# A change to a kernel

A Trainium2 kernel in raw Bass. Each change is traced through the code before it is run; then its result is given, and at the end why.

## The kernel

This version passes the check below. Parts that the changes do not touch are left out, as marked.

~~~python
# ... lines 1 to 3 stand in the diff
ALU = mybir.AluOpType
ACT = mybir.ActivationFunctionType
F32 = mybir.dt.float32
BF16 = mybir.dt.bfloat16
I32 = mybir.dt.int32
AX_X = mybir.AxisListType.X
ds = bass.ds
P = 128
UNROLL = 4
# ... lines 13 to 15 left out
BY_PE = tuple(UNROLL - n for n in EARLY)
SUM_BANKS = 2
RUN = 5
DEEP = 4
def build_gnn(nc, x, src, dst, edge_type, edge_weight, rel, msg_w, msg_b, upd_w, upd_b, gate_w, gate_b, out):
    N, C = x.shape
    H = C // 2
    E = src.shape[0]
    R = rel.shape[0]
    NB = -(-N // P)
    NBX = NB + 1
# ... lines 27 to 33 stand in the diff
    RT = max(d for d in range(1, P + 1) if R % d == 0)
    RK = R // RT
    W0 = H + 2
    W1 = C + 2
# ... lines 38 to 42 left out
    HALF = EC // 2
# ... lines 44 to 48 left out
    CB = C // B4
    BN = max(d for d in range(1, 2 * UNROLL) if NB % d == 0)
    BATCHES = NB // BN
# ... lines 52 to 57 left out
    rec_dram = nc.dram_tensor("edge_records", [E + P, 4], F32).ap()
# ... lines 59 to 61 left out
    x_halves = x.rearrange("n (h c) -> (n h) c", h=2)
    with ExitStack() as ctx:
        def sb(name, shape, dt):
            return ctx.enter_context(nc.sbuf_tensor(name, shape, dt))
        def sem(name):
            return ctx.enter_context(nc.semaphore(name))
        bank = [ctx.enter_context(nc.psum_tensor(f"bank{k}", [P, 512], F32)) for k in range(8)]
        nodes = sb("nodes", [P, NBX * C], F32)
        acc0 = sb("acc0", [P, NBX * W0], F32)
        acc1 = sb("acc1", [P, NBX * W1], F32)
# ... lines 72 to 80 stand in the diff
        assert R - R // 2 <= 256 and R // 2 <= 256
        iota_free = sb("iota_free", [P, P], F32)
        iota_part = sb("iota_part", [P, 1], F32)
        iota_type = sb("iota_type", [P, RK], F32)
        ident = sb("ident", [P, P], F32)
# ... lines 86 to 88 left out
        later = sb("later", [P, P], F32)
# ... lines 90 to 94 left out
        upd_t = sb("upd_t", [P, 2 * C], F32)
        both_t = sb("both_t", [P, 2 * C], F32)
# ... lines 97 to 121 left out
        work_a, work_b, work_c, pos = (acc1[0:ER, k * EC:(k + 1) * EC] for k in range(9, 13))
        src_block_bf = acc0[0:ER, 0:EC].bitcast(BF16)[:, 0:EC]
        src_shift = acc0[0:ER, 2 * EC:3 * EC].bitcast(I32)
        RUN_AT = 8 * EC + 1024
# ... lines 126 to 134 stand in the diff
        iota_t = acc1[:, 13 * EC:13 * EC + T]
        assert 13 * EC + T <= NBX * W1
        w_nat = sb("w_nat", [P, 4 * C], F32)
        gate_bb = sb("gate_bb", [P, 1], F32)
        gate_z = sb("gate_z", [P, RK], F32)
        gate = sb("gate", [P, RK], F32)
        bias_col = sb("bias_col", [P, 2], F32)
# ... lines 142 to 148 stand in the diff
                    + [ring[:, m * UNROLL * W0:(m + 1) * UNROLL * W0] for m in range(2)])
        run_rows = [ring[:, RING_USED + q * RUN * W0:RING_USED + (q + 1) * RUN * W0] for q in range(2)]
        RING_USED += 2 * RUN * W0
        gate_wb, bias_raw = (ring[:, RING_USED + k * C:RING_USED + (k + 1) * C] for k in range(2))
# ... lines 153 to 161 left out
        weight = [sb(f"weight{q}", [P, UNROLL], F32) for q in range(2)]
# ... lines 163 to 165 left out
        gather_idx = [sb(f"gather_idx{q}", [P, UNROLL], I32) for q in range(2)]
# ... lines 167 to 175 left out
        type_bank_forward, type_bank_backward = bank[5], bank[6][:, W1:W1 + P]
# ... lines 177 to 183 left out
        assert RK <= UNROLL and RUN * P <= UNROLL * W1
        rel_sb, rel_out = product[0][:, 0:RK * C], product[1][:, 0:RK * W1]
        rel_rest = product[0][0:RT, 0:RK * W1]
# ... lines 187 to 192 stand in the diff
        src_sum = acc1[:, 0:NBX * W0]
        h_rows = product
# ... lines 195 to 201 left out
        under_root = [sb(f"under_root{q}", [P, 2 * BN], F32) for q in range(2)]
        roots = [sb(f"roots{q}", [P, 2 * BN], F32) for q in range(2)]
        rroots = [sb(f"rroots{q}", [P, 2 * BN], F32) for q in range(2)]
# ... lines 205 to 218 left out
        y1 = [ring[:, q * BN * C:(q + 1) * BN * C] for q in range(2)] + [acc0[:, 2 * BN * C:3 * BN * C]]
# ... lines 220 to 259 left out
        acc0_zero = sem("acc0_zero")
        src_sum_zero = sem("src_sum_zero")
        run_sel = sem("run_sel")
        run_counted = sem("run_counted")
        src_counted = sem("src_counted")
# ... lines 265 to 277 left out
        gate_lin = sem("gate_lin")
# ... lines 279 to 285 left out
        early_copied = sem("early_copied")
        early_onehot_ready = sem("early_onehot_ready")
        early_rows_done = sem("early_rows_done")
# ... lines 289 to 305 left out
        onehot_turned_done = sem("onehot_turned_done")
        onehot_turned_copied = sem("onehot_turned_copied")
# ... lines 308 to 314 stand in the diff
        summed = sem("summed")
        acc0_added = sem("acc0_added")
# ... lines 317 to 322 left out
        y_ready = sem("y_ready")
        stats_ready = sem("stats_ready")
        var_ready = sem("var_ready")
        eps_added = sem("eps_added")
        roots_ready = sem("roots_ready")
        rroots_ready = sem("rroots_ready")
# ... lines 329 to 341 left out
        acc1_zero = sem("acc1_zero")
# ... lines 343 to 356 left out
        staged_ready = sem("staged_ready")
        turned_done = sem("turned_done")
# ... lines 359 to 370 stand in the diff
            return ap.rearrange("(b p) c -> p b c", p=P)[:, ds(first, n), 0:width]
        def tiles(ap, n):
            return ap.rearrange("p (s c) -> p s c", s=n)
        def columns(engine, table, first, n, most):
            _, values = nc.values_load_multi_w_load_instructions(
                table[0:1, ds(first, n)], engines=(engine,), min_val=0, max_val=most,
                skip_runtime_bounds_check_because="the tables hold only what most allows")
            return values
        STORES = 2 if IN_BACKWARD[0] else 1
        assert all((b > 0) == (STORES == 2) for b in IN_BACKWARD)
        GATHERED = 16 * UNROLL
        block = ctx.enter_context(nc.Block())
        @block.sync
        def _(sp):
# ... lines 385 to 399 left out
            for m, w in enumerate((msg_w, upd_w)):
                for o, line in enumerate(blocks(w)):
                    for c, piece in enumerate(line):
                        p0, c0 = (o % 2) * CB, (2 * m + o // 2) * C + c * CB
                        sp.dma_start(w_nat[p0:p0 + CB, c0:c0 + CB], piece).then_inc(weights_in, 16)
            sp.dma_start(bias_raw[:, :], upd_b.rearrange("(a b) c -> a (b c)", a=1).broadcast_to([P, C])
                         ).then_inc(weights_in, 16)
            sp.dma_start(bias_col[:, :], msg_b.rearrange("(k b) c -> (b c) k", k=2), allow_slow_non_contiguous=True).then_inc(weights_in, 16)
# ... lines 408 to 414 stand in the diff
                        sp.dma_start(records[:, ds(i * (8 * UNROLL) + 4 * (q * UNROLL + s), 4)],
# ... lines 416 to 421 stand in the diff
                             ).then_inc(run_in[q], 16)
            sp.wait_ge(run_tables_ready, 1)
            for m in range(DEEP):
                sp.wait_ge(rows_stored[m], 16 * UNROLL * ROUNDS)
            load_run(0, 0)
            load_run(0, 1)
            with sp.Fori(1, PAIRS) as i:
# ... lines 429 to 434 stand in the diff
                    sp.dma_start(blocks_of(h_dram, W1, g * BN + first, end - first),
                                 tiles(h_rows[h][:, 0:(end - first) * W1], end - first)).then_inc(h_stored[h], 16)
            with sp.Fori(0, BATCHES) as g:
                store_h(g)
            for q in range(2):
                sp.wait_ge(early_rows_stored[q], 16 * PAIRS * STORES)
# ... lines 441 to 458 left out
        def _(pool):
# ... lines 460 to 506 left out
            for k in range(2):
                pool.wait_ge(rel_split, k + 1)
                pool.tensor_tensor(rel_rest, (rel_rest if k else rel_out[0:RT, :]), rel_part[k],
                                   ALU.subtract).then_inc(rel_rest_ready, 1)
            pool.wait_ge(ones_set, 6)
            def scatter_rows(n, m):
# ... lines 513 to 515 left out
                pool.sem_inc(wait_holder, 1)
                for s in range(UNROLL):
                    pool.indirect_dma_start(row_dram, bass.IndirectOffsetOnAxis(ap=scatter_idx[m][:, s:s + 1], axis=0),
                                            out_rows[m][:, s * W0:(s + 1) * W0], None).then_inc(rows_stored[m], 16)
# ... lines 520 to 538 stand in the diff
                for q in range(2):
                    n = i * 2 + (q + 1)
                    pool.wait_ge(idx1_ready, n)
                    pool.wait_ge(product_ready, n)
                    pool.sem_inc(wait_holder, 1)
# ... lines 544 to 548 left out
        def _(act):
# ... lines 550 to 573 left out
            act.copy(tiles(rel_out[0:RT, :], RK)[:, :, C:C + 1].rearrange("p k a -> p (k a)"), gate[0:RT, :]).then_inc(gated, 1)
            act.wait_ge(gated, RK + 1)
            act.copy(rel_part[0], rel_out[0:RT, :]).then_inc(rel_split, 1)
            act.wait_ge(tables_spread, 1)
            for k in range(2):
                act.copy(tile_base[:, k * (T // 2):(k + 1) * (T // 2)], bank[4 + 2 * k][:, 0:T // 2]).then_inc(tile_base_ready, 1)
            for k in range(1, 3):
                act.wait_ge(rel_rest_ready, k)
                act.copy(rel_part[k], rel_rest).then_inc(rel_split, 1)
# ... lines 583 to 592 stand in the diff
                act.wait_ge(rows_ready, i * 2 + (q + 1))
                act.copy(weight[q][:, :], rec_col(i, q, 2)).then_inc(weight_ready, 1)
            def type_column(i, q, e, first, num):
                act.wait_ge(early_spread, e)
                act.activation(type_col[q][:, 0:num], rec_col(i, q, 3)[:, first:first + num], ACT.Copy, scale=1.0,
                               bias=-float(R // 2)).then_inc(early_col_ready, 1)
            def copy_early_types(spread, e, num):
                act.wait_ge(early_spread, e + 2)
                act.wait_ge(early_onehot_ready, e)
                act.copy(types_early[:, 0:num * P], spread[:, 0:num * P]).then_inc(early_copied, 1)
# ... lines 603 to 622 left out
            def weigh_rows(k, m, peel=False):
# ... lines 624 to 628 left out
                for s in range(UNROLL):
                    scaled = act.mul(out_rows[m][:, s * W0:s * W0 + H], row_out_bank[q][:, s * P:s * P + H],
                                     weight[q][:, s:s + 1])
                scaled.then_inc(rows_ready, 1)
            def forward(k, m, peel=False, last=False):
                q = m % 2
                n = k * DEEP + (m + 1)
                following = not (last and m == DEEP - 1)
                if following:
                    columns0(k * (DEEP // 2) + (m + 1) // 2, 1 - q)
                    type_column(k * (DEEP // 2) + (m + 1) // 2, 1 - q, n + 1, 0, IN_FORWARD[1 - q])
                if m:
                    keep_forward(k, m - 1, peel)
                elif not peel:
                    keep_forward(k - 1, DEEP - 1)
                if following:
                    copy_turned_onehot(n + 1, 1 - q)
# ... lines 646 to 657 stand in the diff
            for m in range(DEEP):
                forward(0, m, peel=True)
# ... lines 660 to 674 stand in the diff
                for o, c in ((0, 3), (1, 2), (2, 3)):
                    p0, c0 = (o % 2) * CB, (2 * m + o // 2) * C + c * CB
                    act.mul(w_nat[p0:p0 + CB, c0:c0 + CB], w_nat[p0:p0 + CB, c0:c0 + CB], -1.0).then_inc(negated, 1)
# ... lines 678 to 682 left out
            def keep_backward(i, q):
                keep_early_rows(row_bank_backward, kept_backward, i * 2 + q, q, i * 2 + (q + 1 + G), i + PAIRS,
# ... lines 685 to 700 stand in the diff
                    elif not first:
                        keep_backward(i - 1, 1)
                    if q == 0:
                        early_backward(i, 1)
# ... lines 705 to 710 stand in the diff
                backward(0, q, first=True)
            with act.Fori(1, PAIRS - 1) as i:
# ... lines 713 to 719 left out
            act.activation(root_dst[:, :], deg_dst[:, :], ACT.Sqrt).then_inc(root_dst_ready, 1)
# ... lines 721 to 771 left out
            def stage_node(b):
                act.activation(x1_staged, nodes[:, ds(b * C, C)], ACT.Identity, scale=x1_scale[:, ds(b, 1)],
                               bias=x1_shift[:, ds(b, 1)]).then_inc(x1_staged_ready, 1)
# ... lines 775 to 789 left out
            def stage(b):
                act.copy(staged[b % 2], acc1[:, b * W1:b * W1 + C]).then_inc(staged_ready, 1)
            def copy_turned(b):
# ... lines 793 to 800 stand in the diff
                    act.wait_ge(coef_ready, BATCHES + g + 1)
                    if g >= 2:
                        act.wait_ge(out_stored[q], g // 2 * 16)
                y = act.activation(y_out[q][:, j * C:(j + 1) * C], y1[g % 3][:, j * C:(j + 1) * C], ACT.Identity,
                                   scale=rroots[q][:, j:j + 1], bias=shift[q][:, j:j + 1])
# ... lines 806 to 824 left out
        def _(dve):
            count = [0]
            def link(ins):
                count[0] += 1
                ins.then_inc(prep, 1)
                dve.wait_ge(prep, count[0])
# ... lines 831 to 857 left out
            for b in range(NB):
# ... lines 859 to 869 left out
                if b == CHECK_AT + 2:
                    dve.wait_ge(disorder_summed, 1)
                    link(dve.tensor_copy(cum[0:1, NBX + 1:NBX + 3], bank[5][0:1, 0:2]))
                    dve.tensor_scalar(disorder[:, :], cum[0:1, NBX + 1:NBX + 2], cum[0:1, NBX + 2:NBX + 3], float(E), ALU.add,
# ... lines 874 to 896 stand in the diff
                count_mask(src_block_bf, b, NB + b)
            dve.wait_ge(tables_spread, 1)
            TH = T // 2
            off_f = acc1[0:1, 11 * EC:11 * EC + T]
# ... lines 901 to 904 left out
            dve.tensor_scalar(tile_offset[:, :], off_f, float(E), None, ALU.min).then_inc(tables_ready, 1)
# ... lines 906 to 950 left out
            def keys(i, q):
# ... lines 952 to 959 left out
                dve.tensor_scalar(src_block[:, :], src_int[q][:, :], P.bit_length() - 1, None,
                                  ALU.arith_shift_right).then_inc(src_block_ready, 1)
# ... lines 962 to 964 left out
                dve.scalar_tensor_tensor(out=valid[q][:, :], in0=local, scalar=float(P), in1=not_neg[:, :],
                                         op0=ALU.is_lt, op1=ALU.mult).then_inc(valid_ready, 1)
                dve.wait_ge(src_block_ready, n)
                dve.wait_ge(valid_ready, n)
                dve.scalar_tensor_tensor(out=block_rel[:, :], in0=src_block[:, :], scalar=float(NB), in1=valid[q][:, :],
                                         op0=ALU.subtract, op1=ALU.mult).then_inc(block_rel_ready, 1)
            def source_blocks(q, n):
# ... lines 972 to 977 stand in the diff
                    dve.wait_ge(rows_stored[m], k * (16 * UNROLL))
                dve.scalar_tensor_tensor(out=tiles(out_rows[m], UNROLL)[:, :, H + 1], in0=field(i, q, 1), scalar=FAR,
                                         in1=valid[q][:, :], op0=ALU.subtract, op1=ALU.mult).then_inc(key_ready, 1)
            def positions(m, n):
                q = m % 2
                dve.wait_ge(ranked, n)
                dve.tensor_tensor(ranked_sb[:, :], rank_bank[:, 0:UNROLL * NBX], block_onehot[q][:, :],
                                  ALU.mult).then_inc(ranked_copied, 1)
                dve.wait_ge(ranked_copied, n)
                dve.tensor_reduce(position[:, :], tiles(ranked_sb[:, :], UNROLL), AX_X, ALU.add).then_inc(position_ready, 1)
# ... lines 988 to 996 left out
            def forward(k, m, last=False, peel=False):
                n, q = k * DEEP + (m + 1), m % 2
                following = not (last and m == DEEP - 1)
                if following:
                    keys(k * (DEEP // 2) + (m + 1) // 2, 1 - q)
                positions(m, n)
                if following:
                    source_blocks(1 - q, n + 1)
                    source_keys(k + (m + 1) // DEEP, (m + 1) % DEEP, peel=peel and m < DEEP - 1)
                    early_onehots(1 - q, n + 1, IN_FORWARD[1 - q])
# ... lines 1007 to 1024 left out
            def run_tables():
# ... lines 1026 to 1030 left out
                dve.tensor_scalar(run_offset[:, :], run_f, float(E), None, ALU.min).then_inc(run_tables_ready, 1)
                dve.tensor_scalar(tiles(sum_col, G)[:, :, 0:UNROLL], tiles(tile_base[0:1, :], G), float(W0) / P, None,
                                  ALU.mult).then_inc(run_tables_ready, 1)
                dve.tensor_scalar(tiles(sum_col, G)[:, :, UNROLL], run_base[0:1, :], FAR, float(W0) / P, ALU.add,
                                  ALU.mult).then_inc(run_tables_ready, 1)
            keys(0, 0)
            source_blocks(0, 1)
            source_keys(0, 0, peel=True)
            early_onehots(0, 1, IN_FORWARD[0])
            run_lengths()
            forward(0, 0, peel=True)
# ... lines 1042 to 1047 stand in the diff
                for m in range(DEEP):
                    forward(k, m)
            for m in range(DEEP):
# ... lines 1051 to 1074 left out
            def backward(i, q, last=False):
                n = i * 2 + (q + 1)
                following = None if last and q else (i, 1) if q == 0 else (i + 1, 0)
                cols = columns(mybir.EngineType.DVE, sum_col, i * (2 * UNROLL + 2) + q * (UNROLL + 1), UNROLL + 1, NB * W0)
# ... lines 1079 to 1121 left out
            def mean_and_var(y, q, n, under, stats_sem, var_sem, eps_sem):
                for j in range(BN):
                    bn = dve.bn_stats(stats[:, 6 * j:6 * j + 6], y[:, j * C:(j + 1) * C])
                bn.then_inc(stats_sem, 1)
                dve.wait_ge(stats_sem, n)
                dve.sem_inc(wait_holder, 1)
                for j in range(BN):
                    bn = dve.bn_aggr(mean_var[q][:, 2 * j:2 * j + 2], stats[:, 6 * j:6 * j + 6])
                bn.then_inc(var_sem, 1)
# ... lines 1131 to 1136 stand in the diff
                                             scalar=rdeg_dst[:, b:b + 1], in1=nodes[:, b * C + H:(b + 1) * C],
                                             op0=ALU.mult, op1=ALU.add)
                    y = dve.scalar_tensor_tensor(out=nodes[:, b * C:b * C + H], in0=src_sum[:, b * W0:b * W0 + H],
                                                 scalar=rdeg_src[:, b:b + 1], in1=nodes[:, b * C:b * C + H],
                                                 op0=ALU.mult, op1=ALU.add)
                y.then_inc(y_ready, 1)
            def spread0(g):
# ... lines 1144 to 1146 left out
                dve.wait_ge(y_ready, g + 1)
# ... lines 1148 to 1193 left out
            def products(i, q):
# ... lines 1195 to 1202 left out
                for t in range(BY_PE[q]):
                    here = slice((EARLY[q] + t) * W1, (EARLY[q] + t) * W1 + C + 1)
                    dve.wait_ge(rel_rows_ready, i * sum(BY_PE) + (q * BY_PE[0] + t + 1))
                    dve.tensor_tensor(product[q][:, here], hg[q][:, here], row_bank[q][t][:, 0:C + 1],
                                      ALU.mult).then_inc(tile_product_ready if t < BY_PE[q] - 1 else product_ready, 1)
            def add_sums1(i, q, cols, which):
                n = i * 2 + (q + 1)
                for s in which:
# ... lines 1211 to 1213 left out
                    dve.tensor_tensor(here, here, bank[s % SUM_BANKS][:, 0:C + 1], ALU.add).then_inc(acc1_added, 1)
            dve.sem_inc(product_ready, 2)
            dve.sem_inc(acc1_added, UNROLL)
            type_onehots(0, 1)
            type_onehots(1, 2)
            onehots(0, 0)
            dve.wait_ge(early_rows_done, 2 * G + 2)
            dve.memset(acc1[:, NBX * W0:], 0.0).then_inc(acc1_zero, 1)
            dve.wait_ge(acc1_zero, 2)
            dve.wait_ge(tables_ready, 3)
            def keep_update(b):
                here = nodes[:, ds(b * C, C)]
                dve.wait_ge(x1_linear_done, b + 1)
                dve.tensor_tensor(here, update_bank[:, C:2 * C], upd_bias[:, :], ALU.add).then_inc(nodes_ready, 1)
            def edges1(i, last=False, update=False):
                for q in range(2):
                    cols = columns(mybir.EngineType.DVE, acc1_col, i * (2 * UNROLL) + q * UNROLL, UNROLL, NB * W1)
# ... lines 1231 to 1243 left out
            with dve.Fori(NB, PAIRS - 1) as i:
                edges1(i)
# ... lines 1246 to 1254 stand in the diff
                if g >= 3:
                    dve.wait_ge(out_built, g - 2)
                for j in range(BN):
# ... lines 1258 to 1260 left out
                    dve.scalar_tensor_tensor(out=agg_part[p], in0=msg_bias[:, :], scalar=acc1[:, b * W1 + C:b * W1 + C + 1],
                                             in1=linear_bank[j][:, 0:C], op0=ALU.mult, op1=ALU.add).then_inc(agg_ready, 1)
                    dve.wait_ge(agg_ready, b + (BN + 1))
                    y = dve.scalar_tensor_tensor(out=y1[g % 3][:, j * C:(j + 1) * C], in0=agg_part[p],
                                                 scalar=dst_scale[:, b:b + 1], in1=nodes[:, b * C:(b + 1) * C],
# ... lines 1266 to 1276 stand in the diff
            dve.sem_inc(agg_ready, BN)
# ... lines 1278 to 1286 stand in the diff
                                      mean_var[q][:, 2 * j:2 * j + 1], rroots[q][:, j:j + 1], ALU.subtract, ALU.mult)
            y.then_inc(out_built, 1)
        @block.tensor
        def _(pe):
            def count_edges(into, b, index):
                pe.wait_ge(mask_ready, index + 1)
                for half in range(2):
                    mm = pe.matmul(into[0:NBX, 0:HALF], pick[0:ER, NBX - b:2 * NBX - b],
                                   mask[index % MASKS][:, half * HALF:(half + 1) * HALF], start=(b == 0 and half == 0),
                                   stop=(b == NB - 1 and half == 1))
                mm.then_inc(mask_counted, 1)
            pe.wait_ge(pick_ready, 3)
            for b in range(NB):
                count_edges(bank[0], b, b)
                if b == CHECK_AT:
                    pe.wait_ge(const_done, 7)
# ... lines 1303 to 1319 stand in the diff
            pe.wait_ge(bucket_ready, 1)
            pe.matmul(bank[3][0:ER, 0:NBX], later[0:ER, 0:ER], bucket[0:ER, :], start=True, stop=False)
            pe.matmul(bank[3][0:ER, 0:NBX], ones[0:ER, 0:ER], cum[0:ER, 0:NBX], start=False,
# ... lines 1323 to 1326 left out
            pe.wait_ge(src_counted, 1)
# ... lines 1328 to 1334 left out
            def turn_onehots(q, n):
                pe.wait_ge(onehot_ready, n)
                for s in range(UNROLL):
                    mm = pe.transpose(onehot_turned_bank[q][:, s * P:(s + 1) * P], onehot[q][:, s * P:(s + 1) * P],
                                      ident_bf[:, :])
                mm.then_inc(onehot_turned_done, 1)
            def count_blocks(q, own, others):
                here = block_onehot[q]
                mm = pe.matmul(rank_bank[:, 0:UNROLL * NBX], own[:, :], here[:, :], start=False, stop=False,
                               skip_group_check=True)
                for s in range(UNROLL):
                    first, end = others(s)
                    if first < end:
                        mm = pe.matmul(tiles(rank_bank[:, 0:UNROLL * NBX], UNROLL)[:, first:end, :], ones_bf[:, :],
# ... lines 1349 to 1382 left out
            def forward(i, q, last=False, first=False, between=None):
                n = i * 2 + (q + 1)
                cols = columns(mybir.EngineType.PE, node_col, i * (2 * UNROLL) + q * UNROLL, UNROLL, NB * C)
                if not first:
                    remaining_edges(1 - q, n - 1)
                earlier_edges(q, n)
                if not (last and q):
                    turn_onehots(1 - q, n + 1)
                    spread_early_types(type_bank_forward, 1 - q, n + 1, IN_FORWARD[1 - q])
                dst_rows(cols, q, n)
                if between:
                    between()
                early_rows(row_bank_forward, q, n, IN_FORWARD[q])
# ... lines 1396 to 1413 left out
            for i in range(1, DEEP // 2):
                for q in range(2):
                    forward(i, q)
# ... lines 1417 to 1428 stand in the diff
                                   start=True, stop=True)
                mm.then_inc(summed, 1)
            def run_sums(i, q):
# ... lines 1432 to 1434 left out
                for j in range(RUN):
                    mm = pe.matmul(run_bank[q], run_onehot[q][:, j * P:(j + 1) * P], run_rows[q][:, j * W0:j * W0 + H + 1],
                                   start=(j == 0), stop=(j == RUN - 1))
                mm.then_inc(run_summed, 1)
# ... lines 1439 to 1584 left out
~~~

## The check

Each version is built for the chip and then run in the instruction-level simulator with its race detector on. The run must end, and the outputs must be finite and agree with the reference within bounds. A version can fail by a data race, a semaphore race, a deadlock, NaN or inf, wrong values, a read of memory that it has not written, or a refusal by the build. The simulator fills memory that was never written with NaN and refuses most reads of bytes that still belong to an earlier tile.

## Change 1, to the kernel above

~~~diff
--- before.py
+++ after.py
@@ -1,3 +1,4 @@
+import functools
 from contextlib import ExitStack
 import concourse.bass as bass
 from concourse import mybir
@@ -27,7 +28,8 @@
     LAST = N - (NB - 1) * P
     ER = max(d for d in range(1, P + 1) if E % d == 0)
     EC = E // ER
-    T = -(-((E + NB * (P - 1)) // P) // (DEEP * UNROLL)) * DEEP * UNROLL
+    NT = -(-E // P)
+    T = -(-(NT + NB - 1) // (DEEP * UNROLL)) * DEEP * UNROLL
     G = T // UNROLL
     PAIRS = G // 2
     ROUNDS = G // DEEP
@@ -72,9 +74,12 @@
         records = sb("records", [P, T * 4], F32)
         tile_base = sb("tile_base", [P, T], F32)
         tile_offset = acc1[0:1, 13 * EC + T:13 * EC + 2 * T].bitcast(I32)
-        node_col = acc1[0:1, 10 * EC:10 * EC + T].bitcast(I32)
-        sum_col = acc1[0:1, 10 * EC + T:10 * EC + T + (UNROLL + 1) * G].bitcast(I32)
-        assert 13 * EC + 2 * T <= NBX * W1 and 10 * EC + T + (UNROLL + 1) * G <= 13 * EC
+        COL_AT = 10 * EC + G
+        node_col = acc1[0:1, COL_AT:COL_AT + T].bitcast(I32)
+        sum_col = acc1[0:1, COL_AT + T:COL_AT + T + (UNROLL + 1) * G].bitcast(I32)
+        assert 13 * EC + 2 * T <= NBX * W1 and COL_AT + T + (UNROLL + 2) * G <= 13 * EC
+        slot_col = acc1[0:1, COL_AT - T - 8:COL_AT - 8].bitcast(I32)
+        assert COL_AT - T - 8 >= 8 * EC + 1024
         acc1_col = acc0[0:1, 2 * BN_C:2 * BN_C + T].bitcast(I32)
         rel_parts = sb("rel_parts", [P, 3 * RK * W1], BF16)
         rel_part = [rel_parts[0:RT, k * RK * W1:(k + 1) * RK * W1] for k in range(3)]
@@ -126,9 +131,8 @@
         in_run = acc1[0:NBX, RUN_AT:RUN_AT + G]
         run_below = acc1[0:NBX, RUN_AT + G:RUN_AT + G + STEPS]
         run_sel_below = acc1[0:NBX, RUN_AT + G + STEPS:RUN_AT + 2 * G + STEPS]
-        run_f = acc1[0:1, 10 * EC + T + (UNROLL + 1) * G:10 * EC + T + (UNROLL + 2) * G]
+        run_f = acc1[0:1, COL_AT + T + (UNROLL + 1) * G:COL_AT + T + (UNROLL + 2) * G]
         assert 3 * EC <= NBX * W0 <= 8 * EC and RUN_AT + 2 * G + STEPS <= 10 * EC
-        assert 10 * EC + T + (UNROLL + 2) * G <= 13 * EC
         pos_i = work_a.bitcast(I32)
         in_block = acc1[0:NBX, 9 * EC:9 * EC + T // 2].bitcast(BF16)
         below_next = acc1[0:NBX, 11 * EC:11 * EC + T]
@@ -142,7 +146,23 @@
         ring = sb("ring", [P, 2 * UNROLL * W1 * 2], F32)
         hg = [ring[:, q * UNROLL * W1:(q + 1) * UNROLL * W1] for q in range(2)]
         rg = [ring[:, (2 + q) * UNROLL * W1:(3 + q) * UNROLL * W1] for q in range(2)]
-        xg = [ring[:, q * UNROLL * H:(q + 1) * UNROLL * H] for q in range(2)]
+        SLOT_GROUPS = 16
+        SLOTS = SLOT_GROUPS * UNROLL
+        GATHER_GROUPS = -(-NT // UNROLL)
+        assert H == P and SLOTS >= NB - 1 + 3 * UNROLL and GATHER_GROUPS % SLOT_GROUPS == 0
+        SLOT_BLOCK = NB - SLOTS * H // C
+        slots = nodes[:, SLOT_BLOCK * C:NB * C]
+        first_again, second_again = (SLOT_BLOCK, 4 * BN), (4 * BN, NB - 1)
+        assert 2 * BN <= SLOT_BLOCK < 4 * BN < NB - 1
+        packed_idx = acc1[:, 13 * EC:13 * EC + T].bitcast(I32)
+        assert GATHER_GROUPS * UNROLL + SLOTS // 2 <= T
+        slot_idx = sb("slot_idx", [P, SLOTS], I32)
+        CHUNKS = -(-NT // P)
+        CHUNK_TILES = [min(P, NT - c * P) for c in range(CHUNKS)]
+        FIRST_TURNED = 4
+        quarter = NBX * W0 // DEEP
+        chunk_rec = [acc0[:, 2 * quarter + 4 * P * c:2 * quarter + 4 * P * (c + 1)] for c in range(CHUNKS - 1)] + [upd_t]
+        assert 2 * quarter + 4 * P * (CHUNKS - 1) <= NBX * W0 and FIRST_TURNED < CHUNKS <= 2 * FIRST_TURNED
         xs = [ring[:, (2 + q) * UNROLL * W0:(3 + q) * UNROLL * W0] for q in range(2)]
         RING_USED = 4 * UNROLL * W0
         out_rows = ([ring[:, RING_USED + m * UNROLL * W0:RING_USED + (m + 1) * UNROLL * W0] for m in range(2)]
@@ -187,6 +207,9 @@
         rel_kept = acc0[:, HALF:HALF + RK * W1]
         assert HALF + RK * W1 <= 2 * EC
         fold_bank, both_bank, bias_bank = bank[6], bank[4], bank[5]
+        arrived_all = [both_t[0:1, p * C:p * C + G].bitcast(I32) for p in range(2)]
+        arrived_col = [[a.rearrange("p (i q) -> p q i", q=2)[:, q, :] for q in range(2)] for a in arrived_all]
+        assert G <= C and P == 1 << 7 and UNROLL == 4
         kept_forward = [product[q][:, 0:AT_ONCE * W1] for q in range(2)]
         kept_backward = [product[q][:, RUN * P:RUN * P + W1] for q in range(2)]
         assert RUN * P + W1 <= UNROLL * W1
@@ -308,7 +331,12 @@
         rows_done = sem("rows_done")
         rows_ready = sem("rows_ready")
         rows_stored = [sem(f"rows_stored{m}") for m in range(DEEP)]
-        idx_ready = sem("idx_ready")
+        packed_in = sem("packed_in")
+        packed_turned = sem("packed_turned")
+        packed_idx_ready = sem("packed_idx_ready")
+        slot_idx_copied = sem("slot_idx_copied")
+        slots_known = sem("slots_known")
+        x_again = [sem(f"x_again{h}") for h in range(2)]
         x_gathered = [sem(f"x_gathered{q}") for q in range(2)]
         x_scaled = sem("x_scaled")
         onehot0_ready = sem("onehot0_ready")
@@ -359,12 +387,6 @@
         turned_copied = sem("turned_copied")
         linear_done = sem("linear_done")
         agg_ready = sem("agg_ready")
-        y1_ready = sem("y1_ready")
-        stats1_ready = sem("stats1_ready")
-        var1_ready = sem("var1_ready")
-        eps1_added = sem("eps1_added")
-        std_ready = sem("std_ready")
-        rstd_ready = sem("rstd_ready")
         out_built = sem("out_built")
         out_stored = [sem(f"out_stored{q}") for q in range(2)]
         def blocks_of(ap, width, first, n):
@@ -408,7 +430,7 @@
             sp.wait_ge(tables_ready, 1)
             sp.wait_ge(pad_stored, 16)
             sp.wait_ge(rec_written, 16)
-            with sp.Fori(0, PAIRS) as i:
+            def load_records(i):
                 for q in range(2):
                     offsets = columns(mybir.EngineType.SP, tile_offset, i * (2 * UNROLL) + q * UNROLL, UNROLL, E)
                     for s in range(UNROLL):
@@ -416,6 +438,15 @@
                                      rec_dram[ds(offsets[s], P), :]).then_inc(rec_in, 16)
                 sp.wait_ge(rec_in, i * (32 * UNROLL) + 32 * UNROLL)
                 sp.sem_inc(wait_holder, 1)
+            with sp.Fori(0, DEEP) as i:
+                load_records(i)
+            sp.wait_ge(src_counted, 1)
+            sp.wait_ge(gate_lin, RK)
+            for c in range(CHUNKS):
+                sp.dma_start(chunk_rec[c][0:CHUNK_TILES[c], :], rec_dram[c * P * P:(c * P + CHUNK_TILES[c]) * P, :].rearrange(
+                    "(t p) f -> t (p f)", p=P)).then_inc(packed_in, 16)
+            with sp.Fori(DEEP, PAIRS) as i:
+                load_records(i)
             def load_run(i, q):
                 off = sp.value_load(run_offset[0:1, ds(i * 2 + q, 1)], min_val=0, max_val=E)
                 sp.dma_start(run_rows[q], row_dram[ds(off, SPAN), :].rearrange("(p j) c -> p (j c)", j=RUN)
@@ -429,6 +460,11 @@
                 for q in range(2):
                     sp.wait_ge(run_summed, i * 2 + (q + 1))
                     load_run(i, q)
+            sp.wait_ge(x_scaled, G + 3)
+            for h, (first, end) in enumerate((first_again, second_again)):
+                sp.dma_start(tiles(nodes[:, first * C:end * C], end - first), x[first * P:end * P, :].rearrange("(b p) c -> p b c", p=P)
+                             ).then_inc(x_again[h], 16)
+            sp.dma_start(nodes[0:LAST, (NB - 1) * C:NB * C], x[(NB - 1) * P:N, :]).then_inc(x_again[1], 16)
             def store_h(g):
                 for h, (first, end) in enumerate(PIECES):
                     sp.wait_ge(h_built, g * 2 + (h + 1))
@@ -520,19 +556,32 @@
             with pool.Fori(0, ROUNDS) as k:
                 for m in range(DEEP):
                     scatter_rows(k * DEEP + (m + 1), m)
-            for m in range(2, DEEP):
-                pool.wait_ge(rows_stored[m], 16 * UNROLL * ROUNDS)
-            def gather_rows(n, q):
-                pool.wait_ge(idx_ready, n)
-                pool.wait_ge(x_scaled, n)
-                pool.sem_inc(wait_holder, 1)
-                for s in range(UNROLL):
-                    pool.indirect_dma_start(xg[q][:, s * H:(s + 1) * H], None, x_halves,
-                                            bass.IndirectOffsetOnAxis(ap=gather_idx[q][:, s:s + 1], axis=0)
-                                            ).then_inc(x_gathered[q], 16)
-            with pool.Fori(0, PAIRS) as i:
-                for q in range(2):
-                    gather_rows(i * 2 + (q + 1), q)
+            def copy_slot_indices(first, half):
+                pool.tensor_copy(slot_idx[:, half * (SLOTS // 2):(half + 1) * (SLOTS // 2)], packed_idx[:, ds(first, SLOTS // 2)]
+                                 ).then_inc(slot_idx_copied, 1)
+            pool.wait_ge(packed_idx_ready, 3)
+            pool.tensor_copy(slot_idx[:, 0:SLOTS // 2], packed_idx[:, 0:SLOTS // 2]).then_inc(slot_idx_copied, 1)
+            def gather_slots(j, first=False):
+                for k in range(SLOT_GROUPS):
+                    q = k % 2
+                    pool.wait_ge(x_scaled, j * SLOT_GROUPS + (k + 1))
+                    if k >= 2 or not first:
+                        pool.wait_ge(x_gathered[q], j * (SLOT_GROUPS // 2 * GATHERED) + k // 2 * GATHERED)
+                    if k % (SLOT_GROUPS // 2) == 0:
+                        pool.wait_ge(slot_idx_copied, j * 2 + (k // (SLOT_GROUPS // 2) + 1))
+                    if k == 2:
+                        copy_slot_indices(j * SLOTS + SLOTS // 2, 1)
+                    elif k == SLOT_GROUPS // 2 + 2:
+                        copy_slot_indices(j * SLOTS + SLOTS, 0)
+                    else:
+                        pool.sem_inc(wait_holder, 1)
+                    for s in range(k * UNROLL, (k + 1) * UNROLL):
+                        pool.indirect_dma_start(slots[:, s * H:(s + 1) * H], None, x_halves,
+                                                bass.IndirectOffsetOnAxis(ap=slot_idx[:, s:s + 1], axis=0)
+                                                ).then_inc(x_gathered[q], 16)
+            gather_slots(0, first=True)
+            with pool.Fori(1, GATHER_GROUPS // SLOT_GROUPS) as j:
+                gather_slots(j)
             for h in range(2):
                 pool.wait_ge(h_stored[h], 16 * BATCHES)
             with pool.Fori(0, PAIRS) as i:
@@ -583,10 +632,6 @@
             def rec_col(i, q, f):
                 return records[:, ds(i * (8 * UNROLL) + 4 * UNROLL * q, 4 * UNROLL)].rearrange(
                     "p (s f) -> p s f", f=4)[:, :, f]
-            def indices0(i, q, peel=False):
-                if not peel:
-                    act.wait_ge(x_gathered[q], i * (16 * UNROLL))
-                act.activation(gather_idx[q][:, :], rec_col(i, q, 1), ACT.Copy, scale=2.0, bias=1.0).then_inc(idx_ready, 1)
             def columns0(i, q):
                 act.wait_ge(rec_in, i * (32 * UNROLL) + 32 * UNROLL)
                 act.copy(src_int[q][:, :], rec_col(i, q, 1)).then_inc(src_int_ready, 1)
@@ -646,12 +691,10 @@
                     copy_early_types(type_bank_forward, n + 1, IN_FORWARD[1 - q])
                 weigh_rows(k, m, peel)
             act.sem_inc(rows_ready, 2)
-            act.sem_inc(x_scaled, 2)
+            act.sem_inc(x_scaled, 3)
             act.sem_inc(early_copied, 1)
             act.sem_inc(early_rows_kept, 1)
             columns0(0, 0)
-            for q in range(2):
-                indices0(0, q, peel=True)
             type_column(0, 0, 1, 0, IN_FORWARD[0])
             copy_turned_onehot(1, 0)
             copy_early_types(type_bank_forward, 1, IN_FORWARD[0])
@@ -660,15 +703,29 @@
             with act.Fori(1, ROUNDS - 1) as k:
                 for m in range(DEEP):
                     forward(k, m)
-            quarter = NBX * W0 // DEEP
             zero = iota_part[:, 0:1].broadcast_to([P, quarter])
+            def clear(table, m, cleared):
+                act.activation(table[:, m * quarter:(m + 1) * quarter], zero, ACT.Copy, bias=0.0, scale=0.0).then_inc(cleared, 1)
+            def packed_indices(part, first, columns_of_bank):
+                act.wait_ge(packed_turned, part)
+                act.activation(packed_idx[:, first:first + (columns_of_bank.stop - columns_of_bank.start)],
+                               type_bank_forward[:, columns_of_bank], ACT.Copy, scale=2.0, bias=1.0).then_inc(packed_idx_ready, 1)
             act.wait_ge(tables_ready, 2)
             act.wait_ge(rec_written, 16)
             act.wait_ge(src_counted, 1)
             for m in range(DEEP):
                 forward(ROUNDS - 1, m, last=True)
-                act.activation(src_sum[:, m * quarter:(m + 1) * quarter], zero, ACT.Copy, bias=0.0, scale=0.0).then_inc(src_sum_zero, 1)
-                act.activation(acc0[:, m * quarter:(m + 1) * quarter], zero, ACT.Copy, bias=0.0, scale=0.0).then_inc(acc0_zero, 1)
+                clear(src_sum, m, src_sum_zero)
+                if m < 2:
+                    clear(acc0, m, acc0_zero)
+                if m == DEEP - 2:
+                    packed_indices(1, 0, slice(0, FIRST_TURNED * P))
+            rest = NT - FIRST_TURNED * P
+            packed_indices(2, FIRST_TURNED * P, slice(0, rest))
+            if NT < GATHER_GROUPS * UNROLL:
+                packed_indices(2, NT, slice(rest - (GATHER_GROUPS * UNROLL - NT), rest))
+            for m in range(2, DEEP):
+                clear(acc0, m, acc0_zero)
             keep_forward(ROUNDS - 1, DEEP - 1)
             act.wait_ge(weights_in, 16 * (2 * B4 * B4 + 2))
             for m in range(2):
@@ -685,16 +742,19 @@
                                 IN_FORWARD[q], IN_BACKWARD[q])
             def backward(i, q, first=False, last=False):
                 n = i * 2 + (q + 1)
-                act.wait_ge(x_scaled, n)
+                cols = columns(mybir.EngineType.Activation, slot_col, i * (2 * UNROLL) + q * UNROLL, UNROLL, (SLOTS - 1) * H)
+                arrived = [act.value_load(arrived_col[p][q][0:1, ds(i, 1)], min_val=GATHERED,
+                                          max_val=GATHER_GROUPS // 2 * GATHERED) for p in range(2)]
+                act.wait_ge(x_scaled, n + 1)
                 act.copy(weight[q][:, :], rec_col(i, q, 2)).then_inc(weight_ready, 1)
                 act.wait_ge(weight_ready, n + G)
-                act.wait_ge(x_gathered[q], i * (16 * UNROLL) + 16 * UNROLL)
+                for p in range(2):
+                    act.wait_ge(x_gathered[p], arrived[p])
+                    act.sem_inc(wait_holder, 1)
                 act.wait_ge(summed, n)
                 for s in range(UNROLL):
-                    scaled = act.mul(xs[q][:, s * W0:s * W0 + H], xg[q][:, s * H:(s + 1) * H], weight[q][:, s:s + 1])
+                    scaled = act.mul(xs[q][:, s * W0:s * W0 + H], slots[:, ds(cols[s], H)], weight[q][:, s:s + 1])
                 scaled.then_inc(x_scaled, 1)
-                if not last:
-                    indices0(i + 1, q)
                 if STORES == 2:
                     if q:
                         keep_backward(i, 0)
@@ -705,6 +765,7 @@
                     elif not last:
                         early_backward(i + 1, 0)
             act.wait_ge(rows_ready, G + 2)
+            act.wait_ge(slots_known, 5)
             if STORES == 2:
                 early_backward(0, 0)
             for q in range(2):
@@ -793,8 +854,8 @@
                 act.wait_ge(turned_done, b + 1)
                 act.copy(turned[b % 2], turned_bank[:, 0:C]).then_inc(turned_copied, 1)
             def root(g):
-                act.wait_ge(eps1_added, g + 1)
-                act.activation(roots[g % 2][:, 0:BN], under_root[g % 2][:, 0:BN], ACT.Sqrt).then_inc(std_ready, 1)
+                act.wait_ge(eps_added, BATCHES + g + 1)
+                act.activation(roots[g % 2][:, 0:BN], under_root[g % 2][:, 0:BN], ACT.Sqrt).then_inc(roots_ready, 1)
             def normalise1(g, j):
                 q = g % 2
                 if j == 0:
@@ -874,23 +935,23 @@
                                       ALU.min).then_inc(disorder_set, 1)
             dve.wait_ge(mask_counted, NB)
             link(dve.tensor_reduce(starts[0:NBX, 2:3], bank[0][0:NBX, 0:HALF], AX_X, ALU.add))
-            link(dve.tensor_scalar(starts_i[0:NBX, 0:1], starts[0:NBX, 2:3], float(P - 1), None, ALU.add))
-            link(dve.tensor_scalar(starts_i[0:NBX, 1:2], starts_i[0:NBX, 0:1], P.bit_length() - 1, None,
-                                   ALU.arith_shift_right))
-            dve.tensor_copy(starts[0:NBX, 3:4], starts_i[0:NBX, 1:2]).then_inc(starts_done, 1)
-            dve.wait_ge(starts_done, 1)
+            dve.sem_inc(starts_done, 1)
+            dve.wait_ge(starts_summed, 1)
+            link(dve.tensor_scalar(starts_i[0:NBX, 0:1], bank[4][0:NBX, 0:1], 0.0, None, ALU.add))
+            link(dve.scalar_tensor_tensor(out=starts_i[0:NBX, 1:2], in0=bank[4][0:NBX, 0:1], scalar=float(P - 1),
+                                          in1=starts[0:NBX, 2:3], op0=ALU.add, op1=ALU.add))
+            link(dve.tensor_scalar(starts_i[0:NBX, 0:2], starts_i[0:NBX, 0:2], P.bit_length() - 1, None, ALU.arith_shift_right))
+            dve.tensor_tensor(starts[0:NBX, 3:4], starts_i[0:NBX, 1:2], starts_i[0:NBX, 0:1], ALU.subtract).then_inc(starts_done, 1)
+            dve.wait_ge(starts_done, 2)
+            link(dve.tensor_copy(starts[0:NBX, 4:5], starts_i[0:NBX, 0:1]))
             link(dve.scalar_tensor_tensor(out=starts[0:NBX, 1:2], in0=unreached[0:NBX, :], scalar=float(T), in1=starts[0:NBX, 3:4],
                                           op0=ALU.mult, op1=ALU.add))
-            dve.wait_ge(starts_summed, 1)
-            link(dve.tensor_copy(starts[0:NBX, 4:6], bank[4][0:NBX, 0:2]))
-            link(dve.scalar_tensor_tensor(out=starts[0:NBX, 0:1], in0=starts[0:NBX, 5:6], scalar=-float(P), in1=starts[0:NBX, 4:5],
-                                          op0=ALU.mult, op1=ALU.add))
+            dve.wait_ge(starts_summed, 2)
+            link(dve.tensor_copy(starts[0:NBX, 5:6], bank[4][0:NBX, 1:2]))
+            link(dve.tensor_tensor(starts[0:NBX, 0:1], starts[0:NBX, 4:5], starts[0:NBX, 5:6], ALU.subtract))
+            link(dve.tensor_scalar(start_bf[0:NBX, 0:1], starts[0:NBX, 0:1], float(P), None, ALU.mult))
             link(dve.tensor_tensor(starts[0:NBX, 6:7], starts[0:NBX, 5:6], starts[0:NBX, 1:2], ALU.add))
             link(dve.tensor_scalar(below_next, iota_t[0:NBX, :], starts[0:NBX, 6:7], None, ALU.is_lt))
-            for k in range(3):
-                link(dve.tensor_copy(start_bf[0:NBX, k:k + 1], starts[0:NBX, 0:1]))
-                if k < 2:
-                    link(dve.tensor_tensor(starts[0:NBX, 0:1], starts[0:NBX, 0:1], start_bf[0:NBX, k:k + 1], ALU.subtract))
             dve.scalar_tensor_tensor(out=in_block, in0=iota_t[0:NBX, :], scalar=starts[0:NBX, 5:6], in1=below_next,
                                      op0=ALU.is_ge, op1=ALU.mult).then_inc(table_sel, 1)
             for b in range(SRC_FIRST):
@@ -972,6 +1033,15 @@
                 dve.wait_ge(block_rel_ready, n)
                 dve.tensor_tensor(tiles(block_onehot[q][:, :], UNROLL), every(iota_block[:, :]), bcast(block_rel[:, :], NBX),
                                   ALU.is_equal).then_inc(block_onehot_ready, 1)
+            def packed_slots():
+                link(dve.tensor_scalar(slot_col[:, :], tile_offset[:, :], (SLOTS - 1) * P, None, ALU.bitwise_and))
+                last_offset = tiles(tile_offset, G)[:, :, UNROLL - 1]
+                link(dve.tensor_scalar(arrived_all[1], last_offset, float(UNROLL * P), None, ALU.add))
+                for p in range(2):
+                    link(dve.tensor_scalar(arrived_all[p], arrived_all[p] if p else last_offset,
+                                           (2 * UNROLL * P).bit_length() - 1, None, ALU.arith_shift_right))
+                    dve.tensor_scalar(arrived_all[p], arrived_all[p], float(GATHERED), float(GATHERED), ALU.mult,
+                                      ALU.max if p else ALU.add).then_inc(slots_known, 2 + p)
             def source_keys(k, m, peel=False):
                 i, q = k * (DEEP // 2) + m // 2, m % 2
                 if not peel:
@@ -1042,6 +1112,7 @@
             run_selection()
             forward(0, 1, peel=True)
             run_tables()
+            packed_slots()
             for m in range(2, DEEP):
                 forward(0, m, peel=True)
             with dve.Fori(1, ROUNDS - 1) as k:
@@ -1131,6 +1202,10 @@
                 dve.wait_ge(var_sem, n)
                 dve.tensor_scalar(under, pairs_of(mean_var[q], 1), EPS, None, ALU.add).then_inc(eps_sem, 1)
             def residual0(g):
+                if g == 2:
+                    dve.wait_ge(x_again[0], 16)
+                if g == 4:
+                    dve.wait_ge(x_again[1], 32)
                 for j in range(BN):
                     b = g * BN + j
                     dve.scalar_tensor_tensor(out=nodes[:, b * C + H:(b + 1) * C], in0=acc0[:, b * W0:b * W0 + H],
@@ -1246,9 +1321,9 @@
             edges1(PAIRS - 1, last=True)
             def coefficients1(g):
                 q = g % 2
-                dve.wait_ge(std_ready, g + 1)
-                dve.reciprocal(rroots[q][:, 0:BN], roots[q][:, 0:BN]).then_inc(rstd_ready, 1)
-                dve.wait_ge(rstd_ready, g + 1)
+                dve.wait_ge(roots_ready, BATCHES + g + 1)
+                dve.reciprocal(rroots[q][:, 0:BN], roots[q][:, 0:BN]).then_inc(rroots_ready, 1)
+                dve.wait_ge(rroots_ready, BATCHES + g + 1)
                 dve.scalar_tensor_tensor(out=shift[q][:, :], in0=pairs_of(mean_var[q], 0), scalar=-1.0,
                                          in1=rroots[q][:, 0:BN], op0=ALU.mult, op1=ALU.mult).then_inc(coef_ready, 1)
             def residual1(g):
@@ -1266,11 +1341,11 @@
                                                  op0=ALU.mult, op1=ALU.add)
                     if g and j == COEFFICIENTS_AT:
                         coefficients1(g - 1)
-                y.then_inc(y1_ready, 1)
-                dve.wait_ge(y1_ready, g + 1)
+                y.then_inc(y_ready, 1)
+                dve.wait_ge(y_ready, BATCHES + g + 1)
                 if g >= 2:
                     dve.wait_ge(out_built, g - 1)
-                mean_and_var(y1[g % 3], g % 2, g + 1, under_root[g % 2][:, 0:BN], stats1_ready, var1_ready, eps1_added)
+                mean_and_var(y1[g % 3], g % 2, BATCHES + g + 1, under_root[g % 2][:, 0:BN], stats_ready, var_ready, eps_added)
             dve.wait_ge(rel_rows_ready, PAIRS * sum(BY_PE))
             dve.wait_ge(dst_scale_ready, 2)
             dve.wait_ge(nodes_ready, NB)
@@ -1278,9 +1353,9 @@
             for g in range(BATCHES):
                 residual1(g)
             last, q = BATCHES - 1, (BATCHES - 1) % 2
-            dve.wait_ge(std_ready, BATCHES)
-            dve.reciprocal(rroots[q][:, 0:BN], roots[q][:, 0:BN]).then_inc(rstd_ready, 1)
-            dve.wait_ge(rstd_ready, BATCHES)
+            dve.wait_ge(roots_ready, 2 * BATCHES)
+            dve.reciprocal(rroots[q][:, 0:BN], roots[q][:, 0:BN]).then_inc(rroots_ready, 1)
+            dve.wait_ge(rroots_ready, 2 * BATCHES)
             dve.wait_ge(out_stored[q], last // 2 * 16)
             for j in range(BN):
                 y = dve.tensor_scalar(y_out[q][:, j * C:(j + 1) * C], y1[last % 3][:, j * C:(j + 1) * C],
@@ -1303,17 +1378,17 @@
                     pe.wait_ge(disorder_counted, 2)
                     pe.matmul(bank[5][0:1, 0:2], ones[0:ER, 0:1], cum[0:ER, NBX + 1:NBX + 3], start=True,
                               stop=True).then_inc(disorder_summed, 1)
-            pe.wait_ge(starts_done, 1)
-            pe.matmul(bank[4][0:NBX, 0:2], later[0:NBX, 0:NBX], starts[0:NBX, 2:4], start=True,
-                      stop=True).then_inc(starts_summed, 1)
+            for k in range(2):
+                pe.wait_ge(starts_done, k + 1)
+                pe.matmul(bank[4][0:NBX, k:k + 1], later[0:NBX, 0:NBX], starts[0:NBX, 2 + k:3 + k], start=True,
+                          stop=True).then_inc(starts_summed, 1)
             pe.wait_ge(table_sel, 1)
             TH = T // 2
             for k in range(2):
                 pe.matmul(bank[4 + 2 * k][:, 0:TH], start_bf[0:NBX, 3:4].broadcast_to([NBX, P]),
                           in_block[:, k * TH:(k + 1) * TH], start=True, stop=True)
-                for part in range(3):
-                    mm = pe.matmul(bank[5 + 2 * k][0:1, 0:TH], start_bf[0:NBX, part:part + 1],
-                                   in_block[:, k * TH:(k + 1) * TH], start=(part == 0), stop=(part == 2))
+                mm = pe.matmul(bank[5 + 2 * k][0:1, 0:TH], start_bf[0:NBX, 0:1], in_block[:, k * TH:(k + 1) * TH],
+                               start=True, stop=True)
             mm.then_inc(tables_spread, 1)
             for b in range(SRC_FIRST):
                 count_edges(bank[1], b, NB + b)
@@ -1417,12 +1492,23 @@
             with pe.Fori(DEEP // 2, PAIRS - 1) as i:
                 for q in range(2):
                     forward(i, q)
+            def turn_packed(part):
+                if part:
+                    pe.wait_ge(packed_idx_ready, 1)
+                else:
+                    pe.wait_ge(packed_in, 16 * CHUNKS)
+                    pe.wait_ge(early_copied, G + 1)
+                for c in range(part * FIRST_TURNED, CHUNKS if part else FIRST_TURNED):
+                    n, c0 = CHUNK_TILES[c], (c - part * FIRST_TURNED) * P
+                    mm = pe.transpose(type_bank_forward[:, c0:c0 + n], chunk_rec[c][0:n, :].rearrange("t (p f) -> t f p", f=4)[:, 1, :],
+                                      ident[0:n, 0:n])
+                mm.then_inc(packed_turned, 1)
             for q in range(2):
-                forward(PAIRS - 1, q, last=True)
+                forward(PAIRS - 1, q, last=True, between=functools.partial(turn_packed, q))
             def dst_sums(i, q):
                 n = i * 2 + (q + 1)
                 pe.wait_ge(onehot0_ready, n)
-                pe.wait_ge(x_scaled, n + 2)
+                pe.wait_ge(x_scaled, n + 3)
                 pe.wait_ge(acc0_added, n * UNROLL)
                 for s in range(UNROLL):
                     mm = pe.matmul(sum_bank[q][s], onehot_w[q][:, s * P:(s + 1) * P], xs[q][:, s * W0:s * W0 + H + 1],
~~~

### Trace

1. The diff, in order.
 - `functools` is imported; `NT`, `T` now count tiles aligned to 128-edge boundaries.
 - `COL_AT` moves `node_col`, `sum_col`, `run_f`; `slot_col` is new, in acc1.
 - `xg` goes; `slots` lies in `nodes`, `packed_idx` over `iota_t`, `chunk_rec` in acc0 and `upd_t`, `arrived_all` in `both_t`; `slot_idx` is a new buffer.
 - Semaphores: `idx_ready` and the six layer-1 ones go; `packed_*`, `slot_idx_copied`, `slots_known`, `x_again` come.
 - SP splits the record loop, loads chunks, and reloads x.
 - Pool gathers packed groups into 64 slots.
 - ACT drops `indices0`, makes packed indices, moves half the acc0 clears, and waits on loaded counts.
 - DVE gets new start arithmetic, `packed_slots`, waits in `residual0`, and merged layer-1 semaphores.
 - PE makes two start sums, one offset matmul per half, `turn_packed`, and waits `x_scaled` at n+3.

2. Starts. Column 0 of bank 4 holds the exclusive edge sum. DVE forms floor(start/128) and floor((start+count+127)/128); their difference is the tile count. PE writes column 1 only at `starts_done` 2, after DVE's reads of column 0. Its `start=True` clears bits, not data, and column 0 is already used. At most one of the two inputs is PSUM in each instruction.

3. Is a single bf16 `start_bf` exact? The value is (floor tile − padded tile)·128. The difference is at most about NB−1 in size, and the slot assertion gives NB ≤ 53. A small integer times 128 is exact in bf16, so dropping the three-part split loses nothing.

4. Edges of an earlier block now lead a tile. `not_neg` times `is_lt` P forms `valid`, which masks both sides. T ≥ NT+NB−1 covers one shared tile per boundary, empty blocks included.

5. `packed_slots`. `tile_offset & 63*128` is an aligned slot column because H == P; the clamp E also masks to a multiple of 128. For group g = t//4 with t = offset/128, even groups arrived are t//8+1 and odd ones (t+4)//8, which the two shifts give, times 64. Every in-place step is behind `link`. `slots_known` gets 2+3 = 5, the value ACT waits for.

6. Can the count exceed what is gathered? With E not a multiple of 128, the last t is NT−1, so g = GATHER_GROUPS−1 and both counts are GATHER_GROUPS/2. With E exactly 512·GATHER_GROUPS, the clamp would give one too many, and `packed_idx_ready` would reach 2 while Pool waits 3. The third increment stands under `if NT < GATHER_GROUPS * UNROLL`. E is not printed; the special third piece suggests a shape with a ragged end. As an example consistent with several assertions, E = 106000 gives NT = 829, 208 groups, 832 indices and three increments. This dependence remains a risk, not a finding.

7. Slot reuse. Gather group n waits `x_scaled >= n`; the initial value is 3, so backward group n−3 is finished. It overwrites packed tiles up to 4(n−16)−1. Their last unpacked reader is at most NB−1 further, below 4(n−3) when 64 ≥ NB−1+12. The assertion `SLOTS >= NB - 1 + 3 * UNROLL` closes the overwrite. Progress: backward n needs packed groups ≤ n (≤ 2 for n = 1, by the `ALU.max`), and group n needs only backward n−3, so no cycle forms.

8. Semaphore ambiguity on `x_gathered`. Within a parity, group k is issued after group k−2 is complete: `j*512 + k//2*64`. For j=1, k=0 this is 512, which is all eight even groups of j=0. Only one group per semaphore is in flight, and ACT waits on multiples of 64.

9. `slot_idx`. The initial copy gives 1. At k=2 half 1 is rewritten: even groups through this j's k=0 are complete, and k=1 waited for all earlier odd ones, so old readers are gone. At k=10 half 0 is rewritten after groups 0–8. Waits run 1, 2, 3 at (j=0,k=0), (j=0,k=8), (j=1,k=0), matching the copies. The last trip copies 32 unused columns past the indices; `GATHER_GROUPS * UNROLL + SLOTS // 2 <= T` keeps them in the old `iota_t`. Whether all 128 partitions of `iota_t` are written is in left-out lines.

10. Does the gather overwrite `nodes` while PE still reads it? Pool waits `packed_idx_ready` 3, hence `packed_turned` 2. PE issues part 1 through `between()` after `dst_rows` of the last forward group, and matmuls complete in program order, per the Trainium skill's TensorE page. The last node read is ordered before the first gather.

11. Bank 5. Part 0 waits `early_copied` G+1: the initial 1 plus G copies, so the last spread types are already out. That copy comes in ACT's `forward(.., DEEP-2)` before `weigh_rows`, and `rows_done` comes from `dst_rows` before `between`. Part 1 waits `packed_idx_ready` 1, set at the end of that same trip. ACT reads part 2 after its own last forward, whose `rows_done` precedes part 1. No cycle shows. Each part fits 512 columns.

12. Transposes: input [n,128] with step 4 in fp32, identity [n,n], output [128,n] fp32; field 1 is the source. With E=106000 the last chunk has n=61, ending at row 106112 ≤ E+128, and SP waits `pad_stored`.

13. acc0. Chunks start at 2·quarter; the quarters 2 and 3 are cleared after `packed_turned` 2, while 0 and 1 do not touch them. The loads wait `src_counted` and `gate_lin`. The removed `rows_stored` wait in Pool guarded `xg`, which lay over `out_rows[2]` and `[3]`; gathers no longer go there.

14. `both_t` and `upd_t`. `arrived_all` must live until ACT's last backward. The lines that write `both_t` are left out; the printed weight work before backward only negates `w_nat`. Nothing printed overwrites it.

15. x reload. SP waits `x_scaled` G+3, after all slot reads, and the last arrival counts cover every gather. `residual0` g=2 starts at 2·BN ≤ SLOT_BLOCK and waits 16; g=4 waits 32, for two DMAs. Rows past LAST keep finite gathered values that no printed line stores in the output.

16. `slot_col` lies within or past the old `in_run` area, written after `run_tables`, above `src_sum`. DVE's memset of acc1 follows its last sums, which need PE, `x_scaled` and therefore ACT's loads.

17. Merged semaphores: layer 1 waits BATCHES+g+1 on `y_ready`, `eps_added`, `roots_ready`, `rroots_ready`; layer 0 contributes BATCHES each, provided its left-out lines increment once per batch. The final wait 2·BATCHES agrees.

18. Weighing. No printed fault remains. The riskiest new access is the gather into `nodes`; `packed_turned` after `dst_rows` closes its start and the SLOTS assertion its reuse. The residue is unseen: the life of `both_t`, the unused `iota_t` columns, and the exact E. The version is expected to pass.

Verdict before the run: it passes the check (chance of passing: 70 in 100).

### Result

The version failed with a data race.

~~~text
RaceCondition: Single-core race (core 0)
WRITE(acc1) without proper synchronization with prior op READ(acc1) which is Pool instruction #1742, but this WRITE is only synchronized with Pool instructions through #1709.
Prior Instruction I-1191 :  PL TensorCopy out=[dt.int32@slot_idx_set:[[64, 128], [1, 32]]] in=[dt.int32@acc1_set:R[Pool_tmp_1196][[12900, 128], [1, 32]]]  update:S[slot_idx_copied]++1
Current Instruction I-4496 : DVE Memset wait:S[early_rows_done]>=442 out=[dt.float32@acc1_set+6500:[[12900, 128], [1, 6400]]] mode=Const constant=0  update:S[acc1_zero]++1
~~~

## Trying a fix

The earlier access is Pool's `tensor_copy` in `copy_slot_indices`, #1742, which reads `packed_idx` in acc1. The later one is DVE's memset of `acc1[:, NBX * W0:]`, from column 6500, which waits only for `early_rows_done` 442 and so knows Pool through #1709. The distance of 33 fits the k=2 copy and the 32 gathers of k=2 to 9, so #1742 is likely the k=10 copy of the last trip. Its increment is awaited only by k=0 of a next trip, which does not exist. No gather uses its result, so neither `x_gathered` nor PE's counts imply it. The added k=10 copy set the fault off. The memset must wait for the last copy; a wait there keeps the loop uniform and covers every copy.

~~~diff
--- before.py
+++ after.py
@@ -1294,4 +1294,5 @@
             onehots(0, 0)
             dve.wait_ge(early_rows_done, 2 * G + 2)
+            dve.wait_ge(slot_idx_copied, GATHER_GROUPS // SLOT_GROUPS * 2 + 1)
             dve.memset(acc1[:, NBX * W0:], 0.0).then_inc(acc1_zero, 1)
             dve.wait_ge(acc1_zero, 2)
~~~

One copy before the trips and two in each give `GATHER_GROUPS // SLOT_GROUPS * 2 + 1` increments, all from Pool, so the wait counts every read of `packed_idx`. Pool makes these copies before its layer-1 gathers and needs nothing that follows the memset, so no deadlock forms. No space is added. What remains is a fault hidden after the memset, chiefly in the merged layer-1 semaphores, whose layer-0 counts are partly left out. Passing is likely. Chance of passing: 85 in 100.

The patched version passed the check.

The message settles which copy it was: it writes `slot_idx` from column 0, which is half 0, and reads acc1 at an address held in a register, so it is the k=10 copy in Pool's `Fori`. The pass confirms that this wait closes the reported race, and no other fault showed; the patched version was not run on a chip. The patch cures the fault: the memset now has a real order after all 27 copies. It gives up nothing of the change, only the memset's freedom to start before the last copy ends. The hidden fault feared in the layer-1 semaphores did not appear.

## Why change 1 failed

The rule, from the message: one engine's write must be synchronized with the completion of another engine's earlier read of the same bytes. Later Pool DMAs do not supply that here, since Pool issues them without having waited for this copy. Before the change the area held no `packed_idx`, and no printed Pool line read it.

On a chip this pair should do no harm (not run): columns 832 to 863 go to `slot_idx`, which no printed line uses again.

The trace in hindsight. Step 9 went wrong. It said the waits run "1, 2, 3 ... matching the copies" and saw that "The last trip copies 32 unused columns past the indices". It checked the early waits but not the last trip, where 27 increments meet a highest wait of 26. It asked whether those columns were in bounds, and not what orders the read before acc1 is cleared.

Step 16 reached the clearing memset, yet traced only ACT's `slot_col` loads. The same question put to `packed_idx` would have found the copy, since `packed_idx` starts at 13·EC, above the memset's start NBX·W0 by the assertion `NBX * W0 <= 8 * EC`. Step 18's "No printed fault remains" was therefore false: the copy, its semaphore and the memset are all printed.

Step 6's full-count risk did not strike. T = 880, which follows from the awaited 442 = 2·G + 2 and T = 4·G, alone still allows NT = 832, but Pool reached the copy in the Fori, which stands after `pool.wait_ge(packed_idx_ready, 3)`, so the third increment was made and NT is below 832. E itself stays unprinted.

Steps 14 and 17 left the life of `both_t` and the merged semaphores open; the patched version passed with both as the change wrote them.

To carry over. When a prefetch copy moves into a loop, compare its final semaphore count with the highest wait: the last, unused copy still reads its source. Any later write over that source must be ordered after it.
